# A change to a kernel

A Trainium2 kernel in raw Bass. Each change is traced through the code before it is run; then its result is given, and at the end why.

## The inputs

From the reference program:

~~~python
kernel_name = 'mk_rec_standalone_d1_rec_r8_6dc839'
~~~

The reference program's inputs, by name, type and shape:

~~~text
r_Xi: int32 [2048, 32]
L0_rec_Xv: float32 [2048, 32, 1]
L0_rec_tables: float32 [32, 6250, 64]
L0_rec_Wqkv: float32 [3, 192, 64]
L0_rec_bqkv: float32 [3, 192]
L0_rec_Wo: float32 [3, 64, 64]
L0_rec_bo: float32 [3, 64]
L0_rec_Wr: float32 [64, 64]
L0_rec_br: float32 [64]
L0_rec_gamma: float32 [64]
L0_rec_beta: float32 [64]
L0_rec_Wf: float32 [2048, 1]
L0_rec_bf: float32 [1]
L0_rec_W1: float32 [2048, 1024]
L0_rec_b1: float32 [1024]
L0_rec_W2: float32 [1024, 512]
L0_rec_b2: float32 [512]
L0_rec_Wd: float32 [512, 1]
L0_rec_bd: float32 [1]
~~~

## The kernel

This version passes the check below. Parts that the changes do not touch are left out, as marked.

~~~python
from contextlib import ExitStack
import concourse.bass as bass
from concourse import mybir
F32 = mybir.dt.float32
BF16 = mybir.dt.bfloat16
I32 = mybir.dt.int32
ALU = mybir.AluOpType
ACT = mybir.ActivationFunctionType
AX = mybir.AxisListType
B, F, V, E, H, L = 2048, 32, 6250, 64, 4, 3
HD = E // H
D1, D2 = 1024, 512
P = 128
NJ = B // P
NDG = NJ // 2
PAIRS = 16
TOK = PAIRS * F
NT = B // (2 * PAIRS)
PB = P // PAIRS
PQ = PAIRS // 4
SLOTS = NT * L
INFLIGHT = 4
# ... lines 23 to 25 left out
KC = F * E // P
KC2 = D1 // P
EPS = 1e-5
SCALE = 1.0 / float(HD) ** 0.5
VC = E + H
def build(nc, Xi, Xv, tables, WqkvT, bqkv, WoT, bo, WrT, br, gamma, beta, Wf, bf,
          W1, b1, W2, b2, Wd, bd, ident_in, out):
    xT_dram = nc.dram_tensor("xT_scratch", (NT, P, TOK), F32, kind="Internal").ap()
    v_dram = nc.dram_tensor("v_scratch", (2, P, TOK), F32, kind="Internal").ap()
    with ExitStack() as ctx:
        def sb(name, shape, dt=F32, to=ctx):
            return to.enter_context(nc.sbuf_tensor(name, shape, dt))
# ... lines 38 to 92 stand in the diff
        h1t_copied = sem("h1t_copied")
        h2_done = sem("h2_done")
# ... lines 95 to 292 stand in the diff
    xw = sb("xw", [P, PAIRS, F])
    z = sb("z", [P, NT * PAIRS])
    kt = sb("kt", [P, TOK])
    qg = [sb(f"qg{i}", [P, PAIRS, 2, F]) for i in range(2)]
    kh = [sb(f"kh{i}", [P, PAIRS, H, F]) for i in range(2)]
# ... lines 298 to 305 left out
    on = sb("on", [P, 2 * PQ, E])
    ot = sb("ot", [P, TOK])
    y = sb("y", [P, 2 * PQ, E])
    ysum = sb("ysum", [P, 2 * PQ])
    cen = sb("cen", [P, 2 * PQ, E])
    sq = sb("sq", [P, 2 * PQ, E])
    sqs = sb("sqs", [P, 2 * PQ])
    var = sb("var", [P, 2 * PQ])
# ... lines 314 to 321 stand in the diff
        rstd_ready xn_ready xw_ready z_ready att_done res_step out_stored""".split()
    S = {n: sem(n) for n in names}
    x_loaded = [sem(f"x_loaded{i}") for i in range(INFLIGHT)]
    v_stored = [sem(f"v_stored{i}") for i in range(2)]
    v_loaded = [sem(f"v_loaded{i}") for i in range(2)]
    def after(b, k, per=1):
        return (b + 1) * per + BODY * per * k
    def after2(b, k, per):
        return (b // 2 + 1) * per + BODY // 2 * per * k
    def over_slots(eng, stages):
        for m in range(LEAD):
            stages(m, 0)
        with eng.Fori(0, TURNS) as k:
            for m in range(LEAD, LEAD + BODY):
# ... lines 336 to 376 stand in the diff
            n = m + 2
            if live(n) and (n % BODY) < INFLIGHT:
                load_x(n, k)
            if live(m - 1):
# ... lines 381 to 387 left out
                src = v_dram[i].rearrange("(a t) (h c) -> h t a c", a=4, h=H)
                for h in range(H):
                    sp.dma_start(vbd[i][F * h:F * h + F, :, HD * h:HD * h + HD, :].rearrange("t a d c -> t a (d c)"),
                                 src[h]).then_inc(v_loaded[i], 16)
        for b in range(2):
            load_x(b, 0)
        over_slots(sp, stages)
# ... lines 395 to 408 stand in the diff
                pool.wait_ge(S["k_ready"], after(m, k))
                if m >= 2:
                    pool.wait_ge(S["s_done1"], after(m - 2, k))
                pool.tensor_tensor(turn[:], turn[:], turn[:], ALU.mult).then_inc(S["kh_turn"], 1)
                for h in range(H):
                    last = pool.tensor_scalar(kh[i][:, :, h, :], kt[:].rearrange("p (a f) -> p a f", f=F),
                                              hmask[:, h:h + 1], 1.0, ALU.mult, ALU.mult)
                last.then_inc(S["kh_ready"], 1)
            if live(m - 3):
                pool.wait_ge(S["var_ready"], after(m - 3, k))
                pool.tensor_tensor(rstd[:], var[:], mhalf[:], ALU.pow).then_inc(S["rstd_ready"], 1)
# ... lines 420 to 444 stand in the diff
                if n % BODY // INFLIGHT == L - 1:
                    act.wait_ge(S["xw_ready"], 1 + INFLIGHT * (n // BODY + k) + n % INFLIGHT)
                    dst = xf[n % 2][:, :, :].rearrange("p a f -> p (a f)")
                else:
                    dst = x[n % INFLIGHT][:]
                act.activation(dst, bank[1][:, :], ACT.Identity, bias=bet[:, 0:1], scale=gam[:, 0:1]).then_inc(S["x_ready"], 1)
# ... lines 451 to 493 left out
    def _(dve):
        for i in range(2):
            dve.memset(vbd[i][:, :, :, :], 0.0).then_inc(S["vbd_zeroed"], 1)
        dve.wait_ge(S["vbd_zeroed"], 2)
        for i in range(2):
# ... lines 499 to 533 stand in the diff
            dve.tensor_reduce(smax[:, a, :], scores, AX.X, ALU.max).then_inc(S["max_step"], 1)
            dve.wait_ge(S["max_step"], after(n, k, 2) - 1 + a)
            if n >= 1:
                dve.wait_ge(S[f"exp_done{a}"], after(n - 1, k))
            dve.tensor_tensor(s[:, a, :, :], scores,
                              smax[:, a, :].rearrange("p (a o) -> p a o", o=1).to_broadcast([P, PAIRS, F]),
                              ALU.subtract).then_inc(S[f"s_sub{a}"], 1)
        def logit(n, k):
# ... lines 542 to 547 left out
            cols = bass.ds(t * PAIRS, PAIRS) if k is not 0 else slice(t * PAIRS, (t + 1) * PAIRS)
            dve.tensor_reduce(z[:, cols], xw[:], AX.X, ALU.add).then_inc(S["z_ready"], 1)
        def stages(m, k):
# ... lines 551 to 593 left out
            if live(m - 3):
# ... lines 595 to 600 left out
                dve.tensor_scalar(var[:], sqs[:], 1.0 / E, EPS, ALU.mult, ALU.add).then_inc(S["var_ready"], 1)
        over_slots(dve, stages)
        logit(SLOTS - 1, 0)
        dve.wait_ge(S["att_done"], 1)
        dve.tensor_tensor(res[:], bank[2][:, 0:NJ], dnn[:], ALU.add).then_inc(S["res_step"], 1)
        for i in range(2):
            dve.wait_ge(S["res_step"], i + 1)
# ... lines 608 to 614 stand in the diff
                pe.wait_ge(S["q_ready"], after(n, k))
                pe.wait_ge(S["kh_ready"], after(n, k))
                for a in range(2):
                    if n >= 1:
                        pe.wait_ge(S[f"pt_ready{a}"], after(n - 1, k))
                    for i in range(8):
                        pair = 8 * a + i
                        last = pe.matmul(bank[4 + a][E * (i % 2):E * (i % 2) + E, P * (i // 2):P * (i // 2) + P],
                                         qg[n % 2][:, pair, :, :], kh[n % 2][:, pair, :, :], start=True, stop=True)
                    last.then_inc(S[f"s_done{a}"], 1)
            if live(m - 4):
# ... lines 626 to 631 left out
                for a in range(PQ):
                    last = pe.transpose(bank[1][:, P * a:P * a + P], xn[:, 2 * a:2 * a + 2, :], ident[:])
# ... lines 634 to 644 left out
            if live(m - 2):
# ... lines 646 to 651 left out
                for a in range(PQ):
                    for p4 in range(4):
                        pair = 4 * a + p4
                        for g in range(2):
                            c = VC * (2 * (a % 2) + g)
                            i = 2 * pair + g
                            last = pe.matmul(bank[6 + a // 2][F * p4:F * p4 + F, c:c + VC],
                                             pt[n % 2][:, i // 16, F * (i % 16):F * (i % 16) + F],
                                             vbd[n % 2][:, p4, :, PQ * g + a], start=True, stop=True)
                last.then_inc(S["pv_done"], 1)
            if live(m - 3):
# ... lines 663 to 671 stand in the diff
            if live(m):
                l = m % BODY // INFLIGHT
                xs = x[m % INFLIGHT]
                if l == 0:
                    pe.wait_ge(x_loaded[m % INFLIGHT], 16 * (m // BODY + 1 + k))
# ... lines 677 to 686 left out
            if live(m - 1):
                n = m - 1
                for a in range(2):
                    pe.wait_ge(S[f"exp_done{a}"], after(n, k))
                    for i in range(4):
                        last = pe.transpose(bank[4 + a][:, P * i:P * i + P], pr[:, a, P * i:P * i + P], ident[:])
# ... lines 693 to 707 stand in the diff
            last = pe.matmul(bank[2][:, 2 * d:2 * d + 2], z[:, P * d:P * d + P], gmask[:], start=True, stop=True)
        last.then_inc(S["att_done"], 1)
# ... lines 710 to 735 left out
~~~

## The check

Each version is built for the chip and then run in the instruction-level simulator with its race detector on. The run must end, and the outputs must be finite and agree with the reference within bounds. A version can fail by a data race, a semaphore race, a deadlock, NaN or inf, wrong values, a read of memory that it has not written, or a refusal by the build. The simulator fills memory that was never written with NaN and refuses most reads of bytes that still belong to an earlier tile. The race detector takes semaphore waits and drains, with what follows from them, as order. Queue order serves between TensorE's matmuls and transposes, except in the row-tile case below; on another engine it does not order a compute instruction's write after an earlier compute instruction's read, whatever the distance. It also counts as data races, when nothing orders them, two engines on one PSUM bank and 32-partition quadrant, reads included; two matmuls from different row tiles of one tiling mode into one bank and quadrant; and two Pool instructions in which different Q7 cores both read or both write the same 16 partitions, the cores being counted from each operand's start partition. A wait on an engine's compute instruction covers its earlier compute instructions. Most reads of SBUF or PSUM bytes last written under another tensor's name are refused, padding included.

## Change 1, to the kernel above

~~~diff
--- before.py
+++ after.py
@@ -38,55 +38,80 @@
         def sem(name):
             return ctx.enter_context(nc.semaphore(name))
         bank = [ctx.enter_context(nc.psum_tensor(f"bank{i}", [P, 512], F32)) for i in range(8)]
-        ident = sb("ident", [P, P])
-        dnn = sb("dnn", [P, NJ])
-        wd_b = sb("wd_b", [P, D2])
-        misc_loaded = sem("misc_loaded")
-        phase_one(nc, ctx, sb, sem, bank, ident, dnn, wd_b, misc_loaded, xT_dram,
-                  Xi, Xv, tables, W1, b1, W2, b2, Wd, ident_in)
-        phase_two(nc, ctx, sb, sem, bank, ident, dnn, xT_dram, v_dram,
-                  WqkvT, bqkv, WoT, bo, WrT, br, gamma, beta, Wf, bf, bd, out)
-def phase_one(nc, ctx, sb, sem, bank, ident, dnn, wd_b, misc_loaded, xT_dram,
-              Xi, Xv, tables, W1, b1, W2, b2, Wd, ident_in):
+        C = {
+            "ident": sb("ident", [P, P]),
+            "dnn": sb("dnn", [P, NJ]),
+            "w": sb("w", [P, L, 5 * P]),
+            "bq": sb("bq", [P, L]),
+            "bk": sb("bk", [P, L]),
+            "bqm": sb("bqm", [P, L, 2]),
+            "gmask": sb("gmask", [P, 2]),
+            "qmask": sb("qmask", [P, 2]),
+            "hmask": sb("hmask", [P, H]),
+            "gam": sb("gam", [P, 1]),
+            "bet": sb("bet", [P, 1]),
+            "wf": sb("wf", [P, F]),
+            "bfd": sb("bfd", [P, 2]),
+            "ones3": sb("ones3", [3, P], BF16),
+            "bias3": sb("bias3", [3, L, 2, P], BF16),
+            "mhalf": sb("mhalf", [P, 2 * PQ]),
+        }
+        phase_one(nc, sb, sem, bank, C, xT_dram, Xi, Xv, tables, WqkvT, bqkv, WoT, bo, WrT, br,
+                  gamma, beta, Wf, bf, W1, b1, W2, b2, Wd, bd, ident_in)
+        phase_two(nc, ctx, sb, sem, bank, C, xT_dram, v_dram, out)
+def phase_one(nc, sb, sem, bank, C, xT_dram, Xi, Xv, tables, WqkvT, bqkv, WoT, bo, WrT, br,
+              gamma, beta, Wf, bf, W1, b1, W2, b2, Wd, bd, ident_in):
+    ident, dnn, w, ones3, bias3 = (C[x] for x in ("ident", "dnn", "w", "ones3", "bias3"))
     with ExitStack() as ph:
         def s1(name, shape, dt=F32):
             return sb(name, shape, dt, ph)
         w1 = s1("w1", [P, KC, D1])
         w2 = s1("w2", [P, KC2, D2])
-        b1r = s1("b1r", [1, D1])
-        b2r = s1("b2r", [1, D2])
-        ones1 = s1("ones1", [1, P])
+        wd_b = s1("wd_b", [P, D2])
+        bias_m = s1("bias_m", [3, D1 + D2])
+        bias_m3 = s1("bias_m3", [3, D1 + D2], BF16)
+        bias_a = s1("bias_a", [3, L, 2, P])
+        keep = s1("keep", [3, 2])
+        bv = s1("bv", [P, L])
+        bv3 = s1("bv3", [P, L, 3])
         xi = s1("xi", [P, NJ * F], I32)
-        base = s1("base", [P, NJ * F], I32)
         neg = s1("neg", [P, NJ * F], I32)
+        base = s1("base", [P, F], I32)
         xv = s1("xv", [P, NJ * F])
-        idx = [s1(f"idx{u}", [P, 2 * F], I32) for u in range(2)]
-        emb = [s1(f"emb{u}", [P, 2, F, E]) for u in range(2)]
-        pairs = s1("pairs", [P, F, 2, E])
+        idx = [s1(f"idx{u}", [P, F], I32) for u in range(2)]
+        emb = [s1(f"emb{u}", [P, F, E]) for u in range(2)]
+        pairs = s1("pairs", [P, F, E, 2])
         xt = s1("xt", [P, P, F])
         et = [s1(f"et{g}", [P, KC, P]) for g in range(2)]
         turn = s1("turn", [1, 1])
-        h1 = s1("h1", [P, D1])
+        h1 = [s1(f"h1_{u}", [P, D1]) for u in range(2)]
         h1t = s1("h1t", [P, KC2, P])
         h2 = s1("h2", [P, D2])
         h2w = s1("h2w", [P, D2])
         logit = s1("logit", [P, 1])
+        xi_loaded = sem("xi_loaded")
         setup_loaded = sem("setup_loaded")
-        w_loaded = sem("w_loaded")
+        b_loaded = sem("b_loaded")
+        w1_loaded = sem("w1_loaded")
+        w2_loaded = sem("w2_loaded")
+        consts_zeroed = sem("consts_zeroed")
+        consts_loaded = sem("consts_loaded")
         base_ready = sem("base_ready")
         idx_all = sem("idx_all")
-        ones_ready = sem("ones_ready")
         idx_cur = sem("idx_cur")
         gather_turn = sem("gather_turn")
         gathered = [sem(f"gathered{u}") for u in range(2)]
-        emb_scaled = sem("emb_scaled")
-        emb_read = sem("emb_read")
-        xt_banks = sem("xt_banks")
-        xt_turned = sem("xt_turned")
-        xt_stored = sem("xt_stored")
-        pairs_ready = sem("pairs_ready")
+        prep = sem("prep")
+        mlp_bias = sem("mlp_bias")
+        att_prep = sem("att_prep")
+        bv_ready = sem("bv_ready")
+        bv_done = sem("bv_done")
+        scaled = sem("scaled")
         et_turned = sem("et_turned")
         et_copied = sem("et_copied")
+        xt_turned = sem("xt_turned")
+        xt_copied = sem("xt_copied")
+        xt_stored = sem("xt_stored")
         h1_done = sem("h1_done")
         h1_relu = sem("h1_relu")
         h1t_turned = sem("h1t_turned")
@@ -95,198 +120,269 @@
         h2_relu = sem("h2_relu")
         dnn_done = sem("dnn_done")
         dnn_stored = sem("dnn_stored")
+        QC, KCOL, VCOL, RC, OC = (i * P for i in range(5))
+        W1_PARTS = 4
         block = ph.enter_context(nc.Block())
+        def over_steps(eng, step, first, stop):
+            for j in range(first, 2):
+                step(j, j % 2, j // 2)
+            turns = (min(stop, NJ - 1) - 2) // 2
+            with eng.Fori(0, turns) as k:
+                for g in range(2):
+                    step(2 * k + 2 + g, g, k + 1)
+            for j in range(2 + 2 * turns, stop):
+                step(j, j % 2, j // 2)
         @block.sync
         def _(sp):
-            sp.dma_start(xi[:], Xi.rearrange("(p j) f -> p (j f)", j=NJ)).then_inc(setup_loaded, 16)
+            sp.dma_start(xi[:], Xi.rearrange("(p j) f -> p (j f)", j=NJ)).then_inc(xi_loaded, 16)
+            sp.dma_start(ident[:], ident_in).then_inc(setup_loaded, 16)
             sp.dma_start(xv[:], Xv.rearrange("(p j) f o -> p (j f o)", j=NJ)).then_inc(setup_loaded, 16)
-            sp.dma_start(ident[:], ident_in).then_inc(setup_loaded, 16)
-            sp.dma_start(b1r[:], b1.rearrange("(o n) -> o n", o=1)).then_inc(w_loaded, 16)
-            sp.dma_start(b2r[:], b2.rearrange("(o n) -> o n", o=1)).then_inc(w_loaded, 16)
-            sp.dma_start(wd_b[:], Wd.rearrange("n o -> (n o)").partition_broadcast(P)).then_inc(w_loaded, 16)
-            sp.dma_start(w1[:], W1.rearrange("(c p) n -> p c n", p=P)).then_inc(w_loaded, 16)
-            sp.dma_start(w2[:], W2.rearrange("(c p) n -> p c n", p=P)).then_inc(w_loaded, 16)
-            with sp.Fori(0, NDG // 2) as k:
-                for u in range(2):
-                    sp.wait_ge(xt_banks, 2 + 8 * (2 * k + u + 1))
-                    sp.dma_start(xT_dram[bass.ds((2 * k + u) * PB, PB)].rearrange("t p c -> p t c"),
-                                 xt[:, :, :].rearrange("p (t a) f -> p t (a f)", t=PB)
-                                 ).then_inc(xt_stored, 16)
-            sp.wait_ge(xt_stored, 16 * NDG)
+            sp.dma_start(bias_m[:, 0:D1], b1.partition_broadcast(3)).then_inc(b_loaded, 16)
+            sp.dma_start(bias_m[:, D1:D1 + D2], b2.partition_broadcast(3)).then_inc(b_loaded, 16)
+            for i in range(W1_PARTS):
+                c = slice(i * KC // W1_PARTS, (i + 1) * KC // W1_PARTS)
+                sp.dma_start(w1[:, c, :], W1.rearrange("(c p) n -> p c n", p=P)[:, c, :]).then_inc(w1_loaded, 16)
+            sp.dma_start(w2[:], W2.rearrange("(c p) n -> p c n", p=P)).then_inc(w2_loaded, 16)
+            sp.dma_start(wd_b[:], Wd.rearrange("n o -> (n o)").partition_broadcast(P)).then_inc(w2_loaded, 16)
+            sp.wait_ge(consts_zeroed, 1)
+            for l in range(L):
+                for g in range(2):
+                    rows = slice(E * g, E * g + E)
+                    for col, part_w in ((QC, WqkvT[l, :, 0:E]), (KCOL, WqkvT[l, :, E:2 * E]),
+                                        (VCOL, WqkvT[l, :, 2 * E:3 * E]), (RC, WrT), (OC, WoT[l])):
+                        sp.dma_start(w[rows, l, col + E * g:col + E * g + E], part_w).then_inc(consts_loaded, 16)
+                    with nc.allow_non_contiguous_dma(reason="64 bias values"):
+                        for b, at in ((C["bq"], 0), (C["bk"], E), (bv, 2 * E)):
+                            sp.dma_start(b[rows, l:l + 1], bqkv[l, at:at + E].rearrange("(e o) -> e o", o=1)
+                                         ).then_inc(consts_loaded, 16)
+                    sp.dma_start(bias_a[:, l, 0, rows], br.partition_broadcast(3)).then_inc(consts_loaded, 16)
+                    sp.dma_start(bias_a[:, l, 1, rows], bo[l].partition_broadcast(3)).then_inc(consts_loaded, 16)
+            with nc.allow_non_contiguous_dma(reason="small constants"):
+                for g in range(2):
+                    rows = slice(E * g, E * g + E)
+                    sp.dma_start(C["gam"][rows, :], gamma.rearrange("(e o) -> e o", o=1)).then_inc(consts_loaded, 16)
+                    sp.dma_start(C["bet"][rows, :], beta.rearrange("(e o) -> e o", o=1)).then_inc(consts_loaded, 16)
+                    sp.dma_start(C["wf"][rows, :], Wf.rearrange("(f e) o -> e (f o)", e=E)).then_inc(consts_loaded, 16)
+                sp.dma_start(C["bfd"][:, 0:1], bf.partition_broadcast(P)).then_inc(consts_loaded, 16)
+                sp.dma_start(C["bfd"][:, 1:2], bd.partition_broadcast(P)).then_inc(consts_loaded, 16)
+            with sp.Fori(0, NDG) as d:
+                sp.wait_ge(xt_copied, 8 * d + 8)
+                for g in range(2):
+                    sp.dma_start(xT_dram[bass.ds(d * PB, PB), E * g:E * g + E].rearrange("t p c -> p t c"),
+                                 xt[g:P:2, :, :].rearrange("p (t a) f -> p t (a f)", t=PB)).then_inc(xt_stored, 16)
+            sp.wait_ge(xt_stored, 32 * NDG)
+        n_consts = 16 * (L * 2 * 10 + 6 + 2)
         @block.gpsimd
         def _(pool):
-            pool.iota(base[:], [[0, NJ], [V, F]], base=0, channel_multiplier=0).then_inc(base_ready, 1)
+            pool.iota(base[:], [[V, F]], base=0, channel_multiplier=0).then_inc(base_ready, 1)
             pool.memset(turn[:], 0.0).then_inc(base_ready, 1)
-            pool.wait_ge(base_ready, 2)
+            pool.memset(C["mhalf"][:], -0.5).then_inc(base_ready, 1)
+            pool.wait_ge(base_ready, 3)
             pool.wait_ge(idx_all, 4)
             rows = tables.rearrange("f v e -> (f v) e")
-            for u in range(2):
-                gather(nc, pool, u, u, idx, xi, idx_cur, emb, rows, gathered, turn, gather_turn)
-            with pool.Fori(1, NDG // 2) as k:
-                for u in range(2):
-                    pool.wait_ge(gathered[u], 32 * F * k)
-                    pool.wait_ge(emb_read, 2 * k + u - 1)
-                    gather(nc, pool, 2 * k + u, u, idx, xi, idx_cur, emb, rows, gathered, turn, gather_turn)
+            def step(j, g, half):
+                if half is not 0:
+                    pool.wait_ge(gathered[g], 16 * F * half)
+                    pool.wait_ge(scaled, j - 1)
+                pool.tensor_copy(idx[g][:], xi[:, bass.ds(j * F, F)] if half is not 0
+                                 else xi[:, j * F:j * F + F]).then_inc(idx_cur, 1)
+                pool.wait_ge(idx_cur, j + 1)
+                pool.tensor_tensor(turn[:], turn[:], turn[:], ALU.mult).then_inc(gather_turn, 1)
+                for f in range(F):
+                    pool.indirect_dma_start(emb[g][:, f, :], None, rows,
+                                            bass.IndirectOffsetOnAxis(idx[g][:, f:f + 1], 0)
+                                            ).then_inc(gathered[g], 16)
+            over_steps(pool, step, 0, NJ)
         @block.vector
         def _(dve):
-            dve.memset(ones1[:], 1.0).then_inc(ones_ready, 1)
-            dve.wait_ge(setup_loaded, 48)
-            dve.wait_ge(base_ready, 2)
+            dve.memset(ones3[:], 1.0).then_inc(prep, 1)
+            dve.memset(w[:], 0.0).then_inc(consts_zeroed, 1)
+            dve.wait_ge(xi_loaded, 16)
             dve.tensor_scalar(neg[:], xi[:], 0.0, float(V), ALU.is_lt, ALU.mult).then_inc(idx_all, 1)
             dve.wait_ge(idx_all, 1)
             dve.tensor_tensor(neg[:], xi[:], neg[:], ALU.add).then_inc(idx_all, 1)
             dve.wait_ge(idx_all, 2)
             dve.tensor_scalar(neg[:], neg[:], float(V - 1), 0.0, ALU.min, ALU.max).then_inc(idx_all, 1)
             dve.wait_ge(idx_all, 3)
-            dve.tensor_tensor(xi[:], neg[:], base[:], ALU.add).then_inc(idx_all, 1)
-            dve.wait_ge(w_loaded, 80)
-            with dve.Fori(0, NDG // 2) as k:
-                for u in range(2):
-                    d = 2 * k + u
-                    dve.wait_ge(gathered[u], 32 * F * (k + 1))
-                    xvd = xv[:, bass.ds(d * 2 * F, 2 * F)].rearrange("p (n o) -> p n o", o=1)\
-                        .to_broadcast([P, 2 * F, E])
-                    dve.wait_ge(xt_turned, 8 * d)
-                    dve.tensor_tensor(pairs[:].rearrange("p f g e -> p g f e"), emb[u][:],
-                                      xvd.rearrange("p (g f) e -> p g f e", g=2), ALU.mult).then_inc(pairs_ready, 1)
-                    dve.wait_ge(pairs_ready, d + 1)
-                    flat = emb[u][:, :, :, :].rearrange("p g f e -> p (g f) e")
-                    dve.tensor_tensor(flat, flat, xvd, ALU.mult).then_inc(emb_scaled, 1)
-                    for g in range(2):
-                        j = 2 * d + g
-                        for c in range(4):
-                            dve.wait_ge(et_turned, 4 * j + c + 1)
-                            dve.tensor_copy(et[g][:, 4 * c:4 * c + 4, :],
-                                            bank[2 + c % 2][:, :].rearrange("p (a b) -> p a b", a=4)
-                                            ).then_inc(et_copied, 1)
-                    for g in range(2):
-                        j = 2 * d + g
-                        for c in range(2):
-                            dve.wait_ge(h1t_turned, 2 * j + c + 1)
-                            dve.tensor_copy(h1t[:, 4 * c:4 * c + 4, :],
-                                            bank[2 + c][:, :].rearrange("p (a b) -> p a b", a=4)
-                                            ).then_inc(h1t_copied, 1)
-                        dve.wait_ge(h2_relu, j + 1)
-                        dve.tensor_tensor_reduce(h2w[:], h2[:], wd_b[:], 1.0, 0.0, ALU.mult, ALU.add,
-                                                 logit[:]).then_inc(dnn_done, 1)
-                        dve.wait_ge(dnn_done, j + 1)
-                        dve.tensor_copy(dnn[:, bass.ds(j, 1)], logit[:]).then_inc(dnn_stored, 1)
-                        dve.wait_ge(dnn_stored, j + 1)
+            dve.wait_ge(base_ready, 3)
+            dve.tensor_tensor(xi[:].rearrange("p (j f) -> p j f", f=F), neg[:].rearrange("p (j f) -> p j f", f=F),
+                              base[:].rearrange("p (o f) -> p o f", o=1).to_broadcast([P, NJ, F]),
+                              ALU.add).then_inc(idx_all, 1)
+            dve.wait_ge(setup_loaded, 32)
+            dve.tensor_scalar(keep[:, 0:1], ident[0:3, 0:1], 1.0, None, ALU.subtract).then_inc(prep, 1)
+            dve.tensor_scalar(keep[:, 1:2], ident[0:3, 2:3], -1.0, None, ALU.mult).then_inc(prep, 1)
+            dve.wait_ge(prep, 3)
+            dve.wait_ge(b_loaded, 32)
+            def split(rows, parts, done):
+                for i in range(2):
+                    dve.tensor_copy(parts, rows).then_inc(done, 1)
+                    dve.wait_ge(done, 2 * i + 1)
+                    dve.scalar_tensor_tensor(rows, parts, keep[:, i:i + 1], rows, ALU.mult, ALU.add).then_inc(done, 1)
+                    dve.wait_ge(done, 2 * i + 2)
+                dve.tensor_copy(parts, rows).then_inc(done, 1)
+            split(bias_m[:], bias_m3[:], mlp_bias)
+            def scale(j, g, half):
+                dve.wait_ge(gathered[g], 16 * F * (half + 1))
+                if half is not 0:
+                    dve.wait_ge(xt_turned, 8 * half)
+                xvj = xv[:, bass.ds(j * F, F)] if half is not 0 else xv[:, j * F:j * F + F]
+                dve.tensor_tensor(pairs[:, :, :, g], emb[g][:],
+                                  xvj.rearrange("p (f o) -> p f o", o=1).to_broadcast([P, F, E]),
+                                  ALU.mult).then_inc(scaled, 1)
+            def copy_et(j, g, c):
+                dve.wait_ge(et_turned, 4 * j + c + 1)
+                dve.tensor_copy(et[g][:, 4 * c:4 * c + 4, :],
+                                bank[(2, 3, 7, 2)[c]][:, :].rearrange("p (a b) -> p a b", a=4)).then_inc(et_copied, 1)
+            def copy_h1t(j, c):
+                dve.wait_ge(h1t_turned, 2 * j + c + 1)
+                dve.tensor_copy(h1t[:, 4 * c:4 * c + 4, :],
+                                bank[(3, 7)[c]][:, :].rearrange("p (a b) -> p a b", a=4)).then_inc(h1t_copied, 1)
+            def step(j, g, half):
+                more = j is not NJ - 1 and j is not NJ
+                if more:
+                    scale(j + 1, 1 - g, half + g)
+                    for c in range(3):
+                        copy_et(j + 1, 1 - g, c)
+                if j is not 0:
+                    copy_h1t(j - 1, 0)
+                if more:
+                    copy_et(j + 1, 1 - g, 3)
+                if j is not 0:
+                    copy_h1t(j - 1, 1)
+                    dve.wait_ge(h2_relu, j)
+                    dve.tensor_tensor_reduce(h2w[:], h2[:], wd_b[:], 1.0, 0.0, ALU.mult, ALU.add,
+                                             logit[:]).then_inc(dnn_done, 1)
+                    dve.wait_ge(dnn_done, j)
+                    dve.tensor_copy(dnn[:, bass.ds(j - 1, 1)] if not isinstance(j, int) else dnn[:, j - 1:j],
+                                    logit[:]).then_inc(dnn_stored, 1)
+                    dve.wait_ge(dnn_stored, j)
+            scale(0, 0, 0)
+            for c in range(4):
+                copy_et(0, 0, c)
+            dve.wait_ge(w2_loaded, 32)
+            over_steps(dve, step, 0, NJ + 1)
+            gmask, hmask, qmask = C["gmask"], C["hmask"], C["qmask"]
+            dve.wait_ge(consts_loaded, n_consts)
+            dve.tensor_copy(bv3[:], bv[:].rearrange("p (l o) -> p l o", o=1).to_broadcast([P, L, 3])).then_inc(bv_ready, 1)
+            dve.tensor_reduce(gmask[:], ident[:].rearrange("p (g c) -> p g c", g=2), AX.X, ALU.add).then_inc(prep, 1)
+            dve.tensor_reduce(hmask[:], ident[:].rearrange("p (g h d) -> p h g d", g=2, h=H), AX.XY, ALU.add).then_inc(prep, 1)
+            dve.wait_ge(prep, 5)
+            dve.tensor_scalar(qmask[:], gmask[:], SCALE, None, ALU.mult).then_inc(prep, 1)
+            dve.wait_ge(prep, 6)
+            for g in range(2):
+                dve.tensor_scalar(C["bqm"][:, :, g], C["bq"][:], qmask[:, g:g + 1], None, ALU.mult).then_inc(prep, 1)
+            dve.wait_ge(bv_done, 1)
+            dve.tensor_tensor(bias_a[:, :, 1, :], bias_a[:, :, 1, :],
+                              bank[6][0:3, 0:L * P].rearrange("p (l c) -> p l c", l=L), ALU.add).then_inc(prep, 1)
+            dve.wait_ge(prep, 9)
+            split(bias_a[:], bias3[:], att_prep)
         @block.scalar
         def _(act):
-            act.wait_ge(ones_ready, 1)
-            act.activation(h2[0:1, 0:P], ones1[:], ACT.Copy).then_inc(xt_banks, 2)
-            with act.Fori(0, NDG // 2) as k:
-                for u in range(2):
-                    d = 2 * k + u
-                    act.wait_ge(xt_stored, 16 * d)
-                    for c in range(8):
-                        act.wait_ge(xt_turned, 8 * d + c + 1)
-                        act.activation(xt[:, :, 4 * c:4 * c + 4].rearrange("p a f -> p f a"),
-                                       bank[c % 2][:, :].rearrange("p (f a) -> p f a", f=4),
-                                       ACT.Copy).then_inc(xt_banks, 1)
-                    for g in range(2):
-                        j = 2 * d + g
-                        for n in range(2):
-                            act.wait_ge(h1_done, 2 * j + n + 1)
-                            if g == 0 and n == 0:
-                                act.wait_ge(h1t_turned, 2 * j)
-                            act.activation(h1[:, 512 * n:512 * n + 512], bank[4 + n][:, :],
-                                           ACT.Relu).then_inc(h1_relu, 1)
-                        act.wait_ge(h2_done, j + 1)
-                        act.wait_ge(dnn_done, j)
-                        act.activation(h2[:], bank[6][:, :], ACT.Relu).then_inc(h2_relu, 1)
+            def step(j, g, half):
+                if j is not NJ:
+                    for n in range(2):
+                        act.wait_ge(h1_done, 2 * j + n + 1)
+                        act.activation(h1[g][:, 512 * n:512 * n + 512], bank[4 + n][:, :],
+                                       ACT.Relu).then_inc(h1_relu, 1)
+                        if n == 0 and g == 0:
+                            if half is not 0:
+                                act.wait_ge(xt_stored, 32 * half)
+                            for c in range(8):
+                                act.wait_ge(xt_turned, 8 * half + c + 1)
+                                act.activation(xt[:, :, 4 * c:4 * c + 4].rearrange("p a f -> p f a"),
+                                               bank[c % 2][:, :].rearrange("p (f a) -> p f a", f=4),
+                                               ACT.Copy).then_inc(xt_copied, 1)
+                if j is not 0:
+                    act.wait_ge(h2_done, j)
+                    if j is not 1:
+                        act.wait_ge(dnn_done, j - 1)
+                    act.activation(h2[:], bank[6][:, :], ACT.Relu).then_inc(h2_relu, 1)
+            over_steps(act, step, 0, NJ + 1)
         @block.tensor
         def _(pe):
-            pe.wait_ge(setup_loaded, 48)
-            pe.wait_ge(ones_ready, 1)
-            pe.wait_ge(w_loaded, 80)
-            with pe.Fori(0, NDG // 2) as k:
-                for u in range(2):
-                    d = 2 * k + u
-                    pe.wait_ge(pairs_ready, d + 1)
+            def turn_et(j, g, c):
+                for i in range(4):
+                    f = 2 * (4 * c + i)
+                    last = pe.transpose(bank[(2, 3, 7, 2)[c]][:, P * i:P * i + P],
+                                        pairs[:, f:f + 2, :, g].rearrange("p f e -> p (f e)"), ident[:])
+                last.then_inc(et_turned, 1)
+            def turn_h1(j, g, c):
+                for i in range(4):
+                    m = 4 * c + i
+                    last = pe.transpose(bank[(3, 7)[c]][:, P * i:P * i + P], h1[g][:, P * m:P * m + P], ident[:])
+                last.then_inc(h1t_turned, 1)
+            def half_h1(j, g, n):
+                if j is not 0:
+                    pe.wait_ge(h1_relu, 2 * (j - 1) + n + 1)
+                cols = slice(512 * n, 512 * n + 512)
+                pe.matmul(bank[4 + n][:, :], ones3[:], bias_m3[:, cols], start=True, stop=False)
+                for c in range(KC):
+                    if j is 0 and n == 0 and c % (KC // W1_PARTS) == 0:
+                        pe.wait_ge(w1_loaded, 16 * (c * W1_PARTS // KC + 1))
+                    last = pe.matmul(bank[4 + n][:, :], et[g][:, c, :], w1[:, c, cols],
+                                     start=False, stop=(c == KC - 1))
+                last.then_inc(h1_done, 1)
+            def step(j, g, half):
+                more = j is not NJ - 1 and j is not NJ
+                if j is not NJ:
+                    pe.wait_ge(et_copied, 4 * j + 4)
+                    half_h1(j, g, 0)
+                if j is not 0 and j is not 1:
+                    pe.wait_ge(h1t_copied, 2 * (j - 1))
+                if more:
+                    pe.wait_ge(scaled, j + 2)
+                    for c in range(3):
+                        turn_et(j + 1, 1 - g, c)
+                if j is not 0:
+                    pe.wait_ge(h1_relu, 2 * j)
+                    if more:
+                        pe.wait_ge(et_copied, 4 * (j + 1) + 2)
+                    turn_h1(j - 1, 1 - g, 0)
+                if more:
+                    pe.wait_ge(et_copied, 4 * (j + 1) + 1)
+                    turn_et(j + 1, 1 - g, 3)
+                if j is not 0:
+                    if more:
+                        pe.wait_ge(et_copied, 4 * (j + 1) + 3)
+                    turn_h1(j - 1, 1 - g, 1)
+                if g == 0 and j is not NJ:
                     for c in range(8):
-                        pe.wait_ge(xt_banks, 8 * d + c + 1)
+                        if half is not 0 or c >= 2:
+                            pe.wait_ge(xt_copied, 8 * half + c - 1)
                         for i in range(4):
                             last = pe.transpose(bank[c % 2][:, P * i:P * i + P],
-                                                pairs[:, 4 * c + i, :, :], ident[:])
+                                                pairs[:, 4 * c + i, :, :].rearrange("p e g -> p (e g)"), ident[:])
                         last.then_inc(xt_turned, 1)
-                    for g in range(2):
-                        j = 2 * d + g
-                        pe.wait_ge(emb_scaled, d + 1)
-                        for c in range(4):
-                            if c >= 2:
-                                pe.wait_ge(et_copied, 4 * j + c - 1)
-                            elif g == 1:
-                                pe.wait_ge(et_copied, 4 * j + c - 1)
-                            else:
-                                pe.wait_ge(h1t_copied, 2 * j)
-                            for i in range(4):
-                                m = 4 * c + i
-                                last = pe.transpose(bank[2 + c % 2][:, P * i:P * i + P],
-                                                    emb[u][:, g, 2 * m:2 * m + 2, :], ident[:])
-                            last.then_inc(et_turned, 1)
-                        if g == 1:
-                            pe.transpose(bank[7][:, 0:P], ident[:], ident[:]).then_inc(emb_read, 1)
-                    for g in range(2):
-                        j = 2 * d + g
-                        pe.wait_ge(et_copied, 4 * j + 4)
-                        if g == 1:
-                            pe.wait_ge(h1_relu, 2 * j)
-                        else:
-                            pe.wait_ge(h1_relu, 2 * j)
-                        for n in range(2):
-                            cols = slice(512 * n, 512 * n + 512)
-                            pe.matmul(bank[4 + n][:, :], ones1[:], b1r[:, cols], start=True, stop=False)
-                            for c in range(KC):
-                                last = pe.matmul(bank[4 + n][:, :], et[g][:, c, :], w1[:, c, cols],
-                                                 start=False, stop=(c == KC - 1))
-                            last.then_inc(h1_done, 1)
-                        pe.wait_ge(h1_relu, 2 * j + 2)
-                        pe.wait_ge(h1t_copied, 2 * j)
-                        pe.wait_ge(et_copied, 8 * d + 8)
-                        for c in range(2):
-                            for i in range(4):
-                                m = 4 * c + i
-                                last = pe.transpose(bank[2 + c][:, P * i:P * i + P],
-                                                    h1[:, P * m:P * m + P], ident[:])
-                            last.then_inc(h1t_turned, 1)
-                        pe.wait_ge(h2_relu, j)
-                        pe.matmul(bank[6][:, :], ones1[:], b2r[:], start=True, stop=False)
-                        pe.wait_ge(h1t_copied, 2 * j + 2)
-                        for c in range(KC2):
-                            last = pe.matmul(bank[6][:, :], h1t[:, c, :], w2[:, c, :],
-                                             start=False, stop=(c == KC2 - 1))
-                        last.then_inc(h2_done, 1)
-def gather(nc, pool, d, u, idx, xi, idx_cur, emb, rows, gathered, turn, gather_turn):
-    pool.tensor_copy(idx[u][:], xi[:, bass.ds(d * 2 * F, 2 * F)]).then_inc(idx_cur, 1)
-    pool.wait_ge(idx_cur, d + 1)
-    pool.tensor_tensor(turn[:], turn[:], turn[:], ALU.mult).then_inc(gather_turn, 1)
-    for g in range(2):
-        for f in range(F):
-            pool.indirect_dma_start(emb[u][:, g, f, :], None, rows,
-                                    bass.IndirectOffsetOnAxis(idx[u][:, g * F + f:g * F + f + 1], 0)
-                                    ).then_inc(gathered[u], 16)
-def phase_two(nc, ctx, sb, sem, bank, ident, dnn, xT_dram, v_dram,
-              WqkvT, bqkv, WoT, bo, WrT, br, gamma, beta, Wf, bf, bd, out):
-    w = sb("w", [P, L, 5 * P])
-    QC, KCOL, VR, OC = 0, P, 2 * P, 4 * P
-    bq = sb("bq", [P, L])
-    bk = sb("bk", [P, L])
-    bqm = sb("bqm", [P, L, 2])
-    gmask = sb("gmask", [P, 2])
-    qmask = sb("qmask", [P, 2])
-    hmask = sb("hmask", [P, H])
-    gam = sb("gam", [P, 1])
-    bet = sb("bet", [P, 1])
-    wf = sb("wf", [P, F])
-    bfd = sb("bfd", [P, 2])
-    bias_f = sb("bias_f", [3, L, 2, 512])
-    bias_t = sb("bias_t", [3, L, 2, 512])
-    part = [sb(f"bias_part{i}", [3, L, 2, 512], BF16) for i in range(3)]
-    bias3 = sb("bias3", [3, L, 2, 512], BF16)
-    ones3 = sb("ones3", [3, P], BF16)
-    mhalf = sb("mhalf", [P, 2 * PQ])
+                if j is not NJ:
+                    half_h1(j, g, 1)
+                if j is not 0:
+                    if j is not 1:
+                        pe.wait_ge(h2_relu, j - 1)
+                    else:
+                        pe.wait_ge(w2_loaded, 32)
+                    pe.matmul(bank[6][:, :], ones3[:], bias_m3[:, D1:D1 + D2], start=True, stop=False)
+                    pe.wait_ge(h1t_copied, 2 * j)
+                    for c in range(KC2):
+                        last = pe.matmul(bank[6][:, :], h1t[:, c, :], w2[:, c, :],
+                                         start=False, stop=(c == KC2 - 1))
+                    last.then_inc(h2_done, 1)
+            pe.wait_ge(setup_loaded, 32)
+            pe.wait_ge(scaled, 1)
+            for c in range(4):
+                if c == 3:
+                    pe.wait_ge(et_copied, 1)
+                turn_et(0, 0, c)
+            pe.wait_ge(mlp_bias, 5)
+            over_steps(pe, step, 0, NJ + 1)
+            pe.wait_ge(bv_ready, 1)
+            pe.wait_ge(h2_relu, NJ)
+            for l in range(L):
+                last = pe.matmul(bank[6][0:3, P * l:P * l + P], bv3[:, l, :], w[:, l, OC:OC + P], start=True, stop=True)
+            last.then_inc(bv_done, 1)
+def phase_two(nc, ctx, sb, sem, bank, C, xT_dram, v_dram, out):
+    QC, KCOL, VCOL, RC, OC = (i * P for i in range(5))
+    ident, dnn, w, bk, bqm, gmask, qmask, hmask, gam, bet, wf, bfd, ones3, bias3, mhalf = (
+        C[n] for n in "ident dnn w bk bqm gmask qmask hmask gam bet wf bfd ones3 bias3 mhalf".split())
     turn = sb("turn2", [1, 1])
     x = [sb(f"x{i}", [P, TOK]) for i in range(INFLIGHT)]
     xf = [sb(f"xf{i}", [P, PAIRS, F]) for i in range(2)]
@@ -314,8 +410,8 @@
     rstd = sb("rstd", [P, 2 * PQ])
     xn = sb("xn", [P, 2 * PQ, E])
     res = sb("res", [P, NJ])
-    names = """consts_zeroed consts_loaded wf_loaded ones_set bias_step consts_ready vbd_zeroed vbd_ready
-        k_done q_done vr_done s_done0 s_done1 pv_done ot_done o_done xt_done
+    names = """turn_ready vbd_zeroed vbd_ready
+        k_done q_done v_done r_done s_done0 s_done1 pv_done ot_done o_done xt_done
         k_ready q_ready kh_turn kh_ready r_ready v_ready ot_ready x_ready
         max_step s_sub0 s_sub1 exp_done0 exp_done1 pt_turned0 pt_turned1 pt_ready0 pt_ready1
         rden_ready on_ready y_sum_ready y_ready ysum_ready cen_ready sq_ready sqs_ready var_ready
@@ -336,41 +432,18 @@
                 stages(m, k)
         for m in range(LEAD + BODY * TURNS, SLOTS + 4):
             stages(m, 0)
+    def over_groups(row):
+        return row.rearrange("p (o c) -> p o c", o=1).to_broadcast([3, PQ, P])
     def live(n):
         return 0 <= n < SLOTS
     block = ctx.enter_context(nc.Block())
     @block.sync
     def _(sp):
-        sp.wait_ge(S["consts_zeroed"], 1)
-        for l in range(L):
-            for g in range(2):
-                rows = slice(E * g, E * g + E)
-                for col, part_w in ((QC, WqkvT[l, :, 0:E]), (KCOL, WqkvT[l, :, E:2 * E]),
-                                    (VR, WqkvT[l, :, 2 * E:3 * E]), (VR + P, WrT), (OC, WoT[l])):
-                    sp.dma_start(w[rows, l, col + E * g:col + E * g + E], part_w).then_inc(S["consts_loaded"], 16)
-                with nc.allow_non_contiguous_dma(reason="64 bias values"):
-                    sp.dma_start(bq[rows, l:l + 1], bqkv[l, 0:E].rearrange("(e o) -> e o", o=1)).then_inc(S["consts_loaded"], 16)
-                    sp.dma_start(bk[rows, l:l + 1], bqkv[l, E:2 * E].rearrange("(e o) -> e o", o=1)).then_inc(S["consts_loaded"], 16)
-            for a in range(2):
-                for g in range(2):
-                    for o, src in ((0, bqkv[l, 2 * E:3 * E]), (P, br)):
-                        c0 = 256 * a + o + E * g
-                        sp.dma_start(bias_f[:, l, 0, c0:c0 + E], src.partition_broadcast(3)).then_inc(S["consts_loaded"], 16)
-            for a in range(8):
-                sp.dma_start(bias_f[:, l, 1, E * a:E * a + E], bo[l].partition_broadcast(3)).then_inc(S["consts_loaded"], 16)
-        with nc.allow_non_contiguous_dma(reason="small constants"):
-            for g in range(2):
-                rows = slice(E * g, E * g + E)
-                sp.dma_start(gam[rows, :], gamma.rearrange("(e o) -> e o", o=1)).then_inc(S["consts_loaded"], 16)
-                sp.dma_start(bet[rows, :], beta.rearrange("(e o) -> e o", o=1)).then_inc(S["consts_loaded"], 16)
-                sp.dma_start(wf[rows, :], Wf.rearrange("(f e) o -> e (f o)", e=E)).then_inc(S["consts_loaded"], 16)
-            sp.dma_start(bfd[:, 0:1], bf.partition_broadcast(P)).then_inc(S["consts_loaded"], 16)
-            sp.dma_start(bfd[:, 1:2], bd.partition_broadcast(P)).then_inc(S["consts_loaded"], 16)
         def load_x(b, k):
             i = b % INFLIGHT
             turn = b // BODY
             if k is not 0 or b >= INFLIGHT:
-                sp.wait_ge(S["vr_done"], after(b - INFLIGHT, k))
+                sp.wait_ge(S["r_done"], after(b - INFLIGHT, k))
             sp.dma_start(x[i][:], xT_dram[bass.ds((turn + k) * INFLIGHT + i, 1)].rearrange("t p c -> (t p) c")
                          if k is not 0 else xT_dram[turn * INFLIGHT + i]).then_inc(x_loaded[i], 16)
         def stages(m, k):
@@ -395,14 +468,10 @@
         sp.wait_ge(S["res_step"], 3)
         sp.dma_start(out.rearrange("(p j) o -> p (j o)", j=NJ), res[:]).then_inc(S["out_stored"], 16)
         sp.wait_ge(S["out_stored"], 16)
-    n_consts = 16 * (L * (2 * 7 + 8 + 8) + 6 + 2)
     @block.gpsimd
     def _(pool):
-        pool.memset(w[:], 0.0).then_inc(S["consts_zeroed"], 1)
-        pool.memset(mhalf[:], -0.5).then_inc(S["ones_set"], 1)
-        pool.memset(turn[:], 0.0).then_inc(S["ones_set"], 1)
-        pool.wait_ge(S["ones_set"], 2)
-        pool.wait_ge(S["consts_ready"], 1)
+        pool.memset(turn[:], 0.0).then_inc(S["turn_ready"], 1)
+        pool.wait_ge(S["turn_ready"], 1)
         def stages(m, k):
             if live(m):
                 i = m % 2
@@ -420,25 +489,19 @@
         over_slots(pool, stages)
     @block.scalar
     def _(act):
-        act.wait_ge(S["consts_ready"], 1)
         def stages(m, k):
             if live(m - 1):
                 n = m - 1
-                act.wait_ge(S["vr_done"], after(n, k))
+                act.wait_ge(S["v_done"], after(n, k))
                 if n >= 2:
                     act.wait_ge(v_stored[n % 2], after2(n - 2, k, 16))
                     act.wait_ge(S["pv_done"], after(n - 2, k))
-                for a in range(2):
-                    last = act.activation(v[n % 2][:, :, :, 2 * a:2 * a + 2].rearrange("p e g a -> p a g e"),
-                                          bank[2 + a][:, :].rearrange("p (a c) -> p a c", a=2)[:, :, 0:P]
-                                          .rearrange("p a (g e) -> p a g e", g=2), ACT.Copy)
-                last.then_inc(S["v_ready"], 1)
+                act.activation(v[n % 2][:, :, :, :].rearrange("p e g a -> p a g e"),
+                               bank[2][:, :].rearrange("p (a g e) -> p a g e", a=PQ, g=2), ACT.Copy).then_inc(S["v_ready"], 1)
+                act.wait_ge(S["r_done"], after(n, k))
                 if n >= 4:
                     act.wait_ge(S["y_sum_ready"], after(n - 4, k))
-                for a in range(2):
-                    last = act.activation(r[n % 4][:, 2 * a:2 * a + 2, :],
-                                          bank[2 + a][:, :].rearrange("p (a c) -> p a c", a=2)[:, :, P:2 * P], ACT.Relu)
-                last.then_inc(S["r_ready"], 1)
+                act.activation(r[n % 4][:].rearrange("p a c -> p (a c)"), bank[3][:, :], ACT.Relu).then_inc(S["r_ready"], 1)
             if live(m - 4):
                 n = m - 4
                 act.wait_ge(S["xt_done"], after(n, k))
@@ -499,35 +562,10 @@
             for h in range(H):
                 last = dve.memset(vbd[i][F * h:F * h + F, :, E + h:E + h + 1, :], 1.0)
         last.then_inc(S["vbd_ready"], 1)
-        dve.tensor_reduce(gmask[:], ident[:].rearrange("p (g c) -> p g c", g=2), AX.X, ALU.add).then_inc(S["bias_step"], 1)
-        dve.tensor_reduce(hmask[:], ident[:].rearrange("p (g h d) -> p h g d", g=2, h=H), AX.XY, ALU.add).then_inc(S["bias_step"], 1)
-        dve.memset(ones3[:], 1.0).then_inc(S["bias_step"], 1)
-        dve.wait_ge(S["consts_loaded"], n_consts)
-        dve.wait_ge(S["bias_step"], 3)
-        dve.tensor_scalar(qmask[:], gmask[:], SCALE, None, ALU.mult).then_inc(S["bias_step"], 1)
-        dve.wait_ge(S["bias_step"], 4)
-        for g in range(2):
-            dve.tensor_scalar(bqm[:, :, g], bq[:], qmask[:, g:g + 1], None, ALU.mult).then_inc(S["bias_step"], 1)
-        dve.tensor_copy(part[0][:], bias_f[:]).then_inc(S["bias_step"], 1)
-        dve.wait_ge(S["bias_step"], 7)
-        dve.tensor_tensor(bias_t[:], bias_f[:], part[0][:], ALU.subtract).then_inc(S["bias_step"], 1)
-        dve.wait_ge(S["bias_step"], 8)
-        dve.tensor_copy(part[1][:], bias_t[:]).then_inc(S["bias_step"], 1)
-        dve.wait_ge(S["bias_step"], 9)
-        dve.tensor_tensor(part[2][:], bias_t[:], part[1][:], ALU.subtract).then_inc(S["bias_step"], 1)
-        dve.tensor_scalar(bias3[:], part[0][:], ident[0:3, 0:1], None, ALU.mult).then_inc(S["bias_step"], 1)
-        for i in range(1, 3):
-            dve.wait_ge(S["bias_step"], 10 + i)
-            dve.scalar_tensor_tensor(bias3[:].rearrange("p l a c -> p (l a c)"),
-                                     part[i][:].rearrange("p l a c -> p (l a c)"), ident[0:3, i:i + 1],
-                                     bias3[:].rearrange("p l a c -> p (l a c)"),
-                                     ALU.mult, ALU.add).then_inc(S["bias_step"], 1)
-        dve.wait_ge(S["bias_step"], 13)
         for i in range(2):
             dve.memset(xf[i][:], 0.0).then_inc(S["xw_ready"], 1)
         dve.memset(rden[:], 0.0).then_inc(S["z_ready"], 1)
-        dve.memset(z[:], 0.0).then_inc(S["consts_ready"], 1)
-        dve.wait_ge(S["consts_ready"], 1)
+        dve.wait_ge(S["z_ready"], 1)
         def maximum(n, k, a):
             dve.wait_ge(S[f"s_done{a}"], after(n, k))
             scores = bank[4 + a][:, :].rearrange("p (a b) -> p a b", b=F)
@@ -608,7 +646,6 @@
             dve.tensor_scalar(res[:], res[:], bfd[:, i:i + 1], None, ALU.add).then_inc(S["res_step"], 1)
     @block.tensor
     def _(pe):
-        pe.wait_ge(S["consts_ready"], 1)
         def stages(m, k):
             if live(m - 1):
                 n = m - 1
@@ -663,9 +700,8 @@
                 n = m - 3
                 ln = n % BODY // INFLIGHT
                 pe.wait_ge(S["ot_ready"], after(n, k))
+                pe.matmul(bank[0][:, :], ones3[:], over_groups(bias3[:, ln, 1, :]), start=True, stop=False)
                 for a in range(PQ):
-                    pe.matmul(bank[0][:, P * a:P * a + P], ones3[:], bias3[:, ln, 1, P * a:P * a + P],
-                              start=True, stop=False)
                     last = pe.matmul(bank[0][:, P * a:P * a + P], ot[:, P * a:P * a + P], w[:, ln, OC:OC + P],
                                      start=False, stop=True)
                 last.then_inc(S["o_done"], 1)
@@ -693,15 +729,18 @@
                     last.then_inc(S[f"pt_turned{a}"], 1)
             if live(m):
                 if m >= 1:
+                    pe.wait_ge(S["v_ready"], after(m - 1, k))
+                for a in range(PQ):
+                    last = pe.matmul(bank[2][:, P * a:P * a + P], xs[:, P * a:P * a + P], w[:, l, VCOL:VCOL + P],
+                                     start=True, stop=True)
+                last.then_inc(S["v_done"], 1)
+                if m >= 1:
                     pe.wait_ge(S["r_ready"], after(m - 1, k))
-                for n in range(2):
-                    for a in range(2):
-                        c = P * (2 * n + a)
-                        pe.matmul(bank[2 + n][:, 256 * a:256 * a + 256], ones3[:],
-                                  bias3[:, l, 0, 256 * a:256 * a + 256], start=True, stop=False)
-                        last = pe.matmul(bank[2 + n][:, 256 * a:256 * a + 256], xs[:, c:c + P],
-                                         w[:, l, VR:VR + 256], start=False, stop=True)
-                last.then_inc(S["vr_done"], 1)
+                pe.matmul(bank[3][:, :], ones3[:], over_groups(bias3[:, l, 0, :]), start=True, stop=False)
+                for a in range(PQ):
+                    last = pe.matmul(bank[3][:, P * a:P * a + P], xs[:, P * a:P * a + P], w[:, l, RC:RC + P],
+                                     start=False, stop=True)
+                last.then_inc(S["r_done"], 1)
         over_slots(pe, stages)
         pe.wait_ge(S["z_ready"], NT + 1)
         for d in range(NDG):
~~~

### Trace

1. Hunks, in order.
 - Allocation: constants move into dict `C`, which outlives phase one. `wd_b`, `bias_m`, `bias_m3`, `bias_a`, `keep`, `bv` and `bv3` are phase-one tensors. `emb`, `idx` and `pairs` change shape and `h1` is doubled. Semaphores are split into `xi_loaded`, `b_loaded`, `w1_loaded`, `w2_loaded` and others.
 - Phase-one engines: rewritten around `over_steps`. Banks: 0,1 for xt; 2,3,7,2 for et; 3,7 for h1t; 4,5 for h1; 6 for h2 and later bv.
 - Phase two: constant loads, bias split, the z memset and `consts_ready` are removed. `vr_done` becomes `v_done` and `r_done`, with bank 2 for v and bank 3 for r. `over_groups` broadcasts the bias.

2. Space. w1 65536, w2 16384, wd_b 2048, the bias tensors about 12300, xi/neg/xv 6144, emb/pairs/xt/et 65536, h1 8192, h1t 4096, h2/h2w 4096, `C` about 10300: roughly 195 KB of the 208 KiB usable. It fits.

3. `over_steps`. `turns = (min(stop, 15) - 2) // 2 = 6`. Steps 0 and 1 are static, 2 to 13 are in the loop, 14 up to `stop` are static. `half` is j//2 throughout. The `is not 0` tests hit only Python integers at j = 0, 1. Every j is visited once.

4. Gather. For j = 2 Pool waits `gathered[0]` 512 and `scaled` 1, so emb[0] has been read by scale(0). `idx_cur` is waited at j+1. DVE waits 512*(half+1), the full count of 32 DMAs, and Pool issues the next 32 on that semaphore only after `scaled`. Ordered.

5. `pairs`. Does scale(j+1) overwrite data still being read? For j+1 = 2 it waits `xt_turned` 8. PE issues those transposes in step 0, after turn_et(0) and turn_et(1). For j+1 = 3 the same wait covers turn_et(1). scale(1) writes the g=1 elements while turn_et(0) reads g=0, which are different bytes. PE waits `scaled` j+2 before the xt transposes of both halves. Closed.

6. Banks 2, 3, 7 at j = 2. `et_copied` 12 at the step's start and `h1t_copied` 2 free all three before turn_et(3, c=0..2). turn_h1 to bank 3 waits `et_copied` 14, chunk 3 to bank 2 waits 13, turn_h1 to bank 7 waits 15. DVE copies in the order 0, 1, 2, h1t, 3, h1t, so no wait needs a later action. At j = 16, `more` is false; `et_copied` 64 was waited in step 15, and `h1t_copied` 30 and `h1_relu` 32 are reachable. No cycle.

7. ACT. Step 0 takes h1 half 0, eight xt copies, then h1 half 1; PE issues in the same order. For half 1 it waits `xt_stored` 32, both stores of d = 0. h1[g] is rewritten only after `h1_done` 2j+1, which follows turn_h1(j-2) on PE. h2 waits `dnn_done` j-1. Closed.

8. Is the bias split right? `keep` is [0,-1,-1] and [0,0,-1]. Row 0 stays b, row 1 becomes b-hi, row 2 becomes b-hi-mid, and the last copy rounds them to bf16. The three rows sum to b through `ones3`. Semaphore values 1 to 5 agree with the waits, and `mlp_bias` 5 is reached.

9. Is `split(bias_a[:], bias3[:], att_prep)` legal? Here `scalar_tensor_tensor` gets three free dimensions, where the removed code flattened them to one. The Trainium skill gives no pattern limit for this instruction, and the dimensions are contiguous. A refusal is possible but cannot be shown from the printed lines.

10. bv. The attention weights of a row sum to one, so v's bias may be added as bv·Wo to the output bias. PE waits `bv_ready`, which follows DVE's `consts_loaded`. The number of constant DMAs is 3*2*10 + 8 = 68, equal to `n_consts`/16. Bank 6 is free after `h2_relu` 16. Closed.

11. Weights. SP issues, without any wait between them:
`sp.dma_start(w1[:, c, :], ...).then_inc(w1_loaded, 16)` four times, for chunks 0-3, 4-7, 8-11 and 12-15. PE, in step 0, does
`pe.wait_ge(w1_loaded, 16 * (c * W1_PARTS // KC + 1))`, that is 16 at c=0, 32 at c=4, 48 at c=8, 64 at c=12.
Does 16 mean that the first DMA has landed? All four DMAs may be in flight, each adding its 16 as up to 16 separate increments. The Trainium skill, on DMA, states that completion is not FIFO per issuing engine, and that with two DMAs in flight on one semaphore a wait for the first one's count can be met by the second's early completions. If part 1 posts eight increments while part 0 has posted eight, the value is 16, yet half of part 0 may be absent.

12. Can another line order them? SP has no wait among the four. `et_copied` and `mlp_bias` concern other data. `b_loaded`, on the same queue, proves nothing about w1. Only the wait for 64 is a full count; 16, 32 and 48 can each be met by different increments. The removed code waited only for the total, `w_loaded` 80. The other shared counters here (`setup_loaded` 32, `b_loaded` 32, `w2_loaded` 32, `consts_loaded`) are also waited at totals.

13. Phase two. z needs no memset, since NT writes of 16 columns cover all 1024. `z_ready` still totals NT+1. Bank 2 is rewritten after `v_ready` m-1 and bank 3 after `r_ready` m-1. load_x waits `r_done`, issued last among the readers of xs in a slot. In bank 3 the 512-column bias matmul starts the bank and the four products follow with `start=False, stop=True`. Whether the final `bias3` copy has finished before phase two rests on what the end of the Block does, which is not printed. Omitted lines could name a removed semaphore; that cannot be seen.

14. Weighing. The pipeline's slots and arithmetic close. The partial waits on `w1_loaded` do not: three waits that different DMAs' increments can meet, present on every run in step 0. A data race on w1 is its consequence, but the ambiguous wait is the primary fault. A build refusal of the four-dimensional `scalar_tensor_tensor` would come earlier but is only possible. The forecast is a semaphore race on `w1_loaded`.

Verdict before the run: it fails with a semaphore race (chance of passing: 14 in 100).

### Result

The version failed with a semaphore race.

~~~text
SemaphoreRace: PE (I-1214) waits for semaphore $103 w1_loaded >= 16, which can be met by SP (I-57) (incremented it to 16) and also by SP (I-60) (incremented it to 64): on hardware the wait may pass after either.
~~~

## Why change 1 failed

Another version passed the same check. Against the failing version (the hunks that bear on the fault; 2 others are left out):

~~~diff
--- before.py
+++ after.py
@@ -92,7 +92,8 @@
         xi_loaded = sem("xi_loaded")
         setup_loaded = sem("setup_loaded")
         b_loaded = sem("b_loaded")
-        w1_loaded = sem("w1_loaded")
+        W1_PARTS = 4
+        w1_loaded = [sem(f"w1_loaded{i}") for i in range(W1_PARTS)]
         w2_loaded = sem("w2_loaded")
         consts_zeroed = sem("consts_zeroed")
         consts_loaded = sem("consts_loaded")
@@ -121,7 +122,6 @@
         dnn_done = sem("dnn_done")
         dnn_stored = sem("dnn_stored")
         QC, KCOL, VCOL, RC, OC = (i * P for i in range(5))
-        W1_PARTS = 4
         block = ph.enter_context(nc.Block())
         def over_steps(eng, step, first, stop):
             for j in range(first, 2):
@@ -141,7 +141,7 @@
             sp.dma_start(bias_m[:, D1:D1 + D2], b2.partition_broadcast(3)).then_inc(b_loaded, 16)
             for i in range(W1_PARTS):
                 c = slice(i * KC // W1_PARTS, (i + 1) * KC // W1_PARTS)
-                sp.dma_start(w1[:, c, :], W1.rearrange("(c p) n -> p c n", p=P)[:, c, :]).then_inc(w1_loaded, 16)
+                sp.dma_start(w1[:, c, :], W1.rearrange("(c p) n -> p c n", p=P)[:, c, :]).then_inc(w1_loaded[i], 16)
             sp.dma_start(w2[:], W2.rearrange("(c p) n -> p c n", p=P)).then_inc(w2_loaded, 16)
             sp.dma_start(wd_b[:], Wd.rearrange("n o -> (n o)").partition_broadcast(P)).then_inc(w2_loaded, 16)
             sp.wait_ge(consts_zeroed, 1)
@@ -318,7 +318,7 @@
                 pe.matmul(bank[4 + n][:, :], ones3[:], bias_m3[:, cols], start=True, stop=False)
                 for c in range(KC):
                     if j is 0 and n == 0 and c % (KC // W1_PARTS) == 0:
-                        pe.wait_ge(w1_loaded, 16 * (c * W1_PARTS // KC + 1))
+                        pe.wait_ge(w1_loaded[c * W1_PARTS // KC], 16)
                     last = pe.matmul(bank[4 + n][:, :], et[g][:, c, :], w1[:, c, cols],
                                      start=False, stop=(c == KC - 1))
                 last.then_inc(h1_done, 1)
~~~

The four W1 part loads share one semaphore: `sp.dma_start(w1[:, c, :], ...).then_inc(w1_loaded, 16)` runs four times on SP with no wait between. In step 0, PE waits `pe.wait_ge(w1_loaded, 16 * (c * W1_PARTS // KC + 1))`, that is 16, 32, 48 and 64.

The four loads can be in flight together, and each adds its 16 in pieces as its DMA engines finish. The sum 16 therefore does not name the first load. The message pairs `>= 16` with I-57, which took the count to 16, and with I-60, which took it to 64. These are likely the first and the fourth part. The waits for 32 and 48 have the same flaw; only 64 is a total.

The rule comes from the message and from the Trainium skill's page on DMA, which asks for one semaphore per in-flight slot. The passing kernel before the change was protected by `pe.wait_ge(w_loaded, 80)`, the total of its five loads.

The repair makes `w1_loaded` a list, increments `w1_loaded[i]` and waits 16 on `w1_loaded[c * W1_PARTS // KC]`. Each wait is then one load's full count, which is a cure. On trn2, PE could read stale weights: the page reports stale data from such sharing. No chip run of this kernel is shown.

The trace in hindsight. Steps 11 and 12 decided it: they list the counts 16, 32, 48 and 64, find no SP wait between the four loads, and keep only 64 as a total. The result settles step 9's doubt about `scalar_tensor_tensor` on three free dimensions: the failing version was built and simulated. Step 13 rested on what the end of the Block does, which is not printed, and on left-out lines for possible leftover uses of removed semaphores; the failing version was built, which closes the second, and the passing version, two of whose hunks are not shown, meets the check, which speaks for the first in the simulator only.

To carry over. When one load is split into several DMAs so that a consumer can start early, check that each partial wait has its own semaphore, or that every increment it does not count is ordered after the wait or after the increments it counts. On a shared one with the DMAs in flight together, only the total count proves that a given part has landed.
